# Separate pool and tag for the expert hidden-activation tile in the second phase of a two-attention, two-MoE kernel

A Trainium2 kernel in Tile, reviewed for correctness before it was run.

## The reference

~~~python
import numpy as np
import jax
import jax.numpy as jnp
def _softmax(x, axis=-1):
    return jax.nn.softmax(x, axis=axis)
def _gelu(x):
    return jax.nn.gelu(x, approximate=True)
def _silu(x):
    return jax.nn.silu(x)
def _sigmoid(x):
    return jax.nn.sigmoid(x)
def _layernorm(x, axis=-1, eps=1e-05):
    m = jnp.mean(x, axis=axis, keepdims=True)
    v = jnp.var(x, axis=axis, keepdims=True)
    return (x - m) / jnp.sqrt(v + eps)
def _scatter_add(tgt, idx, src, axis=0):
    return tgt.at[idx].add(src)
def _segment_sum(src, seg, n):
    return jax.ops.segment_sum(src, seg, n)
kernel_name = 'mk_hybrid_d1_jaxref_r8_fd0317'
def setup_inputs(seed: int=0):
    np.random.seed(seed)
    _w = jnp.asarray
    def _L0_attn_a_setup():
        import jax, jax.numpy as jnp
        import numpy as np
        HIDDEN = 512
        NH = 32
        NKV = 8
        HD = 128
        GS = 128
        BASE = 10000.0
        B, S = (2, 256)
        def _dequant(codes, scales):
            w = codes.astype(jnp.float32) - 8.0
            return w * jnp.repeat(scales, GS, axis=0)
        def _rope(x):
            s, d = (x.shape[2], x.shape[3])
            pos = jnp.arange(s, dtype=jnp.float32)
            inv_freq = 1.0 / BASE ** (jnp.arange(0, d, 2, dtype=jnp.float32) / d)
            f = pos[:, None] * inv_freq[None, :]
            cos = jnp.cos(f)[None, None]
            sin = jnp.sin(f)[None, None]
            xe = x[..., ::2]
            xo = x[..., 1::2]
            re = xe * cos - xo * sin
            ro = xo * cos + xe * sin
            return jnp.stack([re, ro], axis=-1).reshape(x.shape)
        key = jax.random.key(seed)
        ks = jax.random.split(key, 9)
        def codes(k, i, o):
            return jax.random.randint(k, (i, o), 0, 16, dtype=jnp.int32)
        def scales(k, i, o):
            return jax.random.uniform(k, (i // GS, o), dtype=jnp.float32) * 0.02
        return {'hidden_states': jax.random.normal(ks[0], (B, S, HIDDEN), jnp.float32), 'q_codes': codes(ks[1], HIDDEN, NH * HD), 'q_scales': scales(ks[2], HIDDEN, NH * HD), 'k_codes': codes(ks[3], HIDDEN, NKV * HD), 'k_scales': scales(ks[4], HIDDEN, NKV * HD), 'v_codes': codes(ks[5], HIDDEN, NKV * HD), 'v_scales': scales(ks[6], HIDDEN, NKV * HD), 'o_codes': codes(ks[7], NH * HD, HIDDEN), 'o_scales': scales(ks[8], NH * HD, HIDDEN)}
    _L0_attn_a_in = _L0_attn_a_setup()
    def _L0_attn_b_setup():
        import math
        import jax, jax.numpy as jnp
        import numpy as np
        D_MODEL = 512
        N_HEADS = 32
        N_KV_HEADS = 8
        D_HEAD = D_MODEL // N_HEADS
        GROUP = N_HEADS // N_KV_HEADS
        ROPE = dict(rope_theta=500000.0, factor=32.0, hi_freq_factor=4.0, lo_freq_factor=1.0, original_context_length=1024)
        def _rope_cos_sin(head_dim, pos, dtype):
            idx = jnp.arange(0, head_dim, 2, dtype=jnp.float32) / head_dim
            freq = 1.0 / (2.0 * math.pi) * ROPE['rope_theta'] ** (-idx)
            factor, lo, hi = (ROPE['factor'], ROPE['lo_freq_factor'], ROPE['hi_freq_factor'])
            L0 = ROPE['original_context_length']
            freq_low, freq_high = (lo / L0, hi / L0)
            freq_scaled = jnp.where(freq < freq_low, freq / factor, freq)
            smooth = jnp.clip((L0 * freq - lo) / (hi - lo), 0.0, 1.0)
            freq_smooth = (1.0 - smooth) * (freq / factor) + smooth * freq
            is_mid = (freq >= freq_low) & (freq <= freq_high)
            freq = jnp.where(is_mid, freq_smooth, freq_scaled)
            phase = 2.0 * math.pi * pos.astype(jnp.float32)[:, None] * freq[None, :]
            emb = jnp.concatenate([phase, phase], axis=-1)
            return (jnp.cos(emb).astype(dtype), jnp.sin(emb).astype(dtype))
        def _rotate_half(x):
            h = x.shape[-1] // 2
            return jnp.concatenate([-x[..., h:], x[..., :h]], axis=-1)
        key = jax.random.key(seed)
        ks = jax.random.split(key, 5)
        B, T = (1, 256)
        s = 0.02
        return {'resid': jax.random.normal(ks[0], (B, T, D_MODEL), jnp.float32), 'Wq': jax.random.normal(ks[1], (D_MODEL, D_MODEL), jnp.float32) * s, 'Wk': jax.random.normal(ks[2], (D_MODEL, N_KV_HEADS * D_HEAD), jnp.float32) * s, 'Wv': jax.random.normal(ks[3], (D_MODEL, N_KV_HEADS * D_HEAD), jnp.float32) * s, 'Wo': jax.random.normal(ks[4], (D_MODEL, D_MODEL), jnp.float32) * s}
    _L0_attn_b_in = _L0_attn_b_setup()
    def _L0_ffn_setup():
        import jax, jax.numpy as jnp
        import numpy as np
        N_EXPERTS = 8
        TOP_K = 2
        D_MODEL = 512
        RANK = 64
        key = jax.random.key(seed)
        k0, k1, k2, k3 = jax.random.split(key, 4)
        inputs = jax.random.normal(k0, (4, 256, D_MODEL), dtype=jnp.float32)
        gate_w = jax.random.normal(k1, (N_EXPERTS, D_MODEL), dtype=jnp.float32) * 0.02
        lora_A = jax.random.normal(k2, (N_EXPERTS, RANK, D_MODEL), dtype=jnp.float32) * 0.02
        lora_B = jax.random.normal(k3, (N_EXPERTS, D_MODEL, RANK), dtype=jnp.float32) * 0.02
        return {'inputs': inputs, 'gate_w': gate_w, 'lora_A': lora_A, 'lora_B': lora_B}
    _L0_ffn_in = _L0_ffn_setup()
    _d = {'L0_attn_a_hidden_states': _L0_attn_a_in['hidden_states'], 'L0_attn_a_q_codes': _L0_attn_a_in['q_codes'], 'L0_attn_a_q_scales': _L0_attn_a_in['q_scales'], 'L0_attn_a_k_codes': _L0_attn_a_in['k_codes'], 'L0_attn_a_k_scales': _L0_attn_a_in['k_scales'], 'L0_attn_a_v_codes': _L0_attn_a_in['v_codes'], 'L0_attn_a_v_scales': _L0_attn_a_in['v_scales'], 'L0_attn_a_o_codes': _L0_attn_a_in['o_codes'], 'L0_attn_a_o_scales': _L0_attn_a_in['o_scales'], 'L0_attn_b_Wq': _L0_attn_b_in['Wq'], 'L0_attn_b_Wk': _L0_attn_b_in['Wk'], 'L0_attn_b_Wv': _L0_attn_b_in['Wv'], 'L0_attn_b_Wo': _L0_attn_b_in['Wo'], 'L0_ffn_gate_w': _L0_ffn_in['gate_w'], 'L0_ffn_lora_A': _L0_ffn_in['lora_A'], 'L0_ffn_lora_B': _L0_ffn_in['lora_B']}
    _x0 = _d['L0_attn_a_hidden_states']
    _d['L0_attn_a_hidden_states'] = jax.random.normal(jax.random.fold_in(jax.random.key(seed), 1), (2, 512, 512), dtype=_x0.dtype)
    del _x0
    return _d
def reference(L0_attn_a_hidden_states, L0_attn_a_q_codes, L0_attn_a_q_scales, L0_attn_a_k_codes, L0_attn_a_k_scales, L0_attn_a_v_codes, L0_attn_a_v_scales, L0_attn_a_o_codes, L0_attn_a_o_scales, L0_attn_b_Wq, L0_attn_b_Wk, L0_attn_b_Wv, L0_attn_b_Wo, L0_ffn_gate_w, L0_ffn_lora_A, L0_ffn_lora_B):
    def _L0_attn_a_ref(hidden_states, q_codes, q_scales, k_codes, k_scales, v_codes, v_scales, o_codes, o_scales):
        import jax, jax.numpy as jnp
        import numpy as np
        HIDDEN = 512
        NH = 32
        NKV = 8
        HD = 128
        GS = 128
        BASE = 10000.0
        B, S = (2, 256)
        def _dequant(codes, scales):
            w = codes.astype(jnp.float32) - 8.0
            return w * jnp.repeat(scales, GS, axis=0)
        def _rope(x):
            s, d = (x.shape[2], x.shape[3])
            pos = jnp.arange(s, dtype=jnp.float32)
            inv_freq = 1.0 / BASE ** (jnp.arange(0, d, 2, dtype=jnp.float32) / d)
            f = pos[:, None] * inv_freq[None, :]
            cos = jnp.cos(f)[None, None]
            sin = jnp.sin(f)[None, None]
            xe = x[..., ::2]
            xo = x[..., 1::2]
            re = xe * cos - xo * sin
            ro = xo * cos + xe * sin
            return jnp.stack([re, ro], axis=-1).reshape(x.shape)
        b, s, _ = hidden_states.shape
        q = hidden_states @ _dequant(q_codes, q_scales)
        k = hidden_states @ _dequant(k_codes, k_scales)
        v = hidden_states @ _dequant(v_codes, v_scales)
        q = q.reshape(b, s, NH, HD).transpose(0, 2, 1, 3)
        k = k.reshape(b, s, NKV, HD).transpose(0, 2, 1, 3)
        v = v.reshape(b, s, NKV, HD).transpose(0, 2, 1, 3)
        q = _rope(q)
        k = _rope(k)
        rf = NH // NKV
        k = jnp.repeat(k, rf, axis=1)
        v = jnp.repeat(v, rf, axis=1)
        scale = HD ** (-0.5)
        causal = jnp.tril(jnp.ones((s, s), dtype=bool))
        mask = jnp.where(causal, 0.0, -jnp.inf).astype(q.dtype)
        scores = jnp.einsum('bhqd,bhkd->bhqk', q, k) * scale + mask[None, None]
        attn = jax.nn.softmax(scores, axis=-1)
        out = jnp.einsum('bhqk,bhkd->bhqd', attn, v)
        out = out.transpose(0, 2, 1, 3).reshape(b, s, NH * HD)
        return out @ _dequant(o_codes, o_scales)
    def _L0_attn_b_ref(resid, Wq, Wk, Wv, Wo):
        import math
        import jax, jax.numpy as jnp
        import numpy as np
        D_MODEL = 512
        N_HEADS = 32
        N_KV_HEADS = 8
        D_HEAD = D_MODEL // N_HEADS
        GROUP = N_HEADS // N_KV_HEADS
        ROPE = dict(rope_theta=500000.0, factor=32.0, hi_freq_factor=4.0, lo_freq_factor=1.0, original_context_length=1024)
        def _rope_cos_sin(head_dim, pos, dtype):
            idx = jnp.arange(0, head_dim, 2, dtype=jnp.float32) / head_dim
            freq = 1.0 / (2.0 * math.pi) * ROPE['rope_theta'] ** (-idx)
            factor, lo, hi = (ROPE['factor'], ROPE['lo_freq_factor'], ROPE['hi_freq_factor'])
            L0 = ROPE['original_context_length']
            freq_low, freq_high = (lo / L0, hi / L0)
            freq_scaled = jnp.where(freq < freq_low, freq / factor, freq)
            smooth = jnp.clip((L0 * freq - lo) / (hi - lo), 0.0, 1.0)
            freq_smooth = (1.0 - smooth) * (freq / factor) + smooth * freq
            is_mid = (freq >= freq_low) & (freq <= freq_high)
            freq = jnp.where(is_mid, freq_smooth, freq_scaled)
            phase = 2.0 * math.pi * pos.astype(jnp.float32)[:, None] * freq[None, :]
            emb = jnp.concatenate([phase, phase], axis=-1)
            return (jnp.cos(emb).astype(dtype), jnp.sin(emb).astype(dtype))
        def _rotate_half(x):
            h = x.shape[-1] // 2
            return jnp.concatenate([-x[..., h:], x[..., :h]], axis=-1)
        B, T, _ = resid.shape
        q = (resid @ Wq).reshape(B, T, N_HEADS, D_HEAD).transpose(0, 2, 1, 3)
        k = (resid @ Wk).reshape(B, T, N_KV_HEADS, D_HEAD).transpose(0, 2, 1, 3)
        v = (resid @ Wv).reshape(B, T, N_KV_HEADS, D_HEAD).transpose(0, 2, 1, 3)
        cos, sin = _rope_cos_sin(D_HEAD, jnp.arange(T), resid.dtype)
        cos = cos[None, None]
        sin = sin[None, None]
        q = q * cos + _rotate_half(q) * sin
        k = k * cos + _rotate_half(k) * sin
        qg = q.reshape(B, N_KV_HEADS, GROUP, T, D_HEAD)
        att = jnp.einsum('bhgqd,bhkd->bhgqk', qg.astype(jnp.float32), k.astype(jnp.float32)) / math.sqrt(D_HEAD)
        causal = jnp.tril(jnp.ones((T, T), dtype=bool))
        att = jnp.where(causal[None, None, None], att, -jnp.inf)
        probs = jax.nn.softmax(att, axis=-1).astype(resid.dtype)
        ctx = jnp.einsum('bhgqk,bhkd->bhgqd', probs, v)
        out = ctx.reshape(B, N_HEADS, T, D_HEAD).transpose(0, 2, 1, 3).reshape(B, T, D_MODEL)
        return out @ Wo
    def _L0_ffn_ref(inputs, gate_w, lora_A, lora_B):
        import jax, jax.numpy as jnp
        import numpy as np
        N_EXPERTS = 8
        TOP_K = 2
        D_MODEL = 512
        RANK = 64
        x = inputs.reshape(-1, inputs.shape[-1])
        T = x.shape[0]
        gate_probs = jax.nn.softmax(x @ gate_w.T, axis=-1)
        weights, sel = jax.lax.top_k(gate_probs, TOP_K)
        weights = weights / jnp.sum(weights, axis=-1, keepdims=True)
        w_full = jnp.zeros((T, N_EXPERTS), dtype=x.dtype).at[jnp.arange(T)[:, None], sel].add(weights)
        out = jnp.zeros((T, D_MODEL), dtype=x.dtype)
        for e in range(N_EXPERTS):
            y = x @ lora_A[e].T @ lora_B[e].T
            out = out + w_full[:, e:e + 1] * y
        return out.reshape(inputs.shape[:-1] + (D_MODEL,))
    x = L0_attn_a_hidden_states
    x = x + _L0_attn_a_ref(_layernorm(x, axis=-1), L0_attn_a_q_codes, L0_attn_a_q_scales, L0_attn_a_k_codes, L0_attn_a_k_scales, L0_attn_a_v_codes, L0_attn_a_v_scales, L0_attn_a_o_codes, L0_attn_a_o_scales)
    x = x + _L0_ffn_ref(_layernorm(x, axis=-1), L0_ffn_gate_w, L0_ffn_lora_A, L0_ffn_lora_B)
    x = x + _L0_attn_b_ref(_layernorm(x, axis=-1), L0_attn_b_Wq, L0_attn_b_Wk, L0_attn_b_Wv, L0_attn_b_Wo)
    x = x + _L0_ffn_ref(_layernorm(x, axis=-1), L0_ffn_gate_w, L0_ffn_lora_A, L0_ffn_lora_B)
    return x
_drawn_inputs = setup_inputs
def setup_inputs(seed=0):
    import zlib
    import numpy as np
    out = dict(_drawn_inputs(seed))
    spreads = {}
    factors = {'L0_attn_b_Wq': 8.0, 'L0_attn_b_Wk': 8.0}
    for name, (base, spread) in spreads.items():
        noise = np.random.default_rng([zlib.crc32(name.encode()), seed]).standard_normal(out[name].shape)
        drawn = base * np.exp(spread * noise) if base else spread * noise
        out[name] = jnp.asarray(drawn.astype(out[name].dtype))
    for name, factor in factors.items():
        out[name] = (out[name] * factor).astype(out[name].dtype)
    return out
~~~

## The kernel before

This version deadlocked:

~~~text
DeadlockException: Deadlock detected!
Tile we_f1_1_2_8327 (needed by I-8328, InstTensorCopy from kernel.py::423) is waiting for a slot of tag 'we' of pool 'we' (bufs=2); all of that tag's slots are held by we_f1_1_0_8290, we_f1_1_1_8300.
Tile hT_f1_1_8209 (needed by I-8236, InstTensorCopy from kernel.py::420) is waiting for a slot of tag 'xnT' of pool 'xnT' (bufs=2); all of that tag's slots are held by xnT_b_0_8093, xnT_f1_1_8084.
Tile tpk_b_0_0_8240 (needed by I-8241, InstMatmult from kernel.py::487) is waiting for a slot of tag 'x' of pool 'ps_x' (bufs=2); all of that tag's slots are held by ph_f1_1_0_8210, ph_f1_1_1_8237.
If the tiles on a line above must be live at the same time, raise bufs= for their tag or give some of them another tag.
  line 709, in kernel: with tile.TileContext(nc) as tc:
~~~

~~~python
from contextlib import ExitStack
import numpy as np
import concourse.bass as bass
import concourse.tile as tile
from concourse import mybir
from concourse.bass import ts
from concourse.masks import make_causal_mask, make_identity
from concourse._compat import with_exitstack
F32 = mybir.dt.float32
I32 = mybir.dt.int32
F32R = mybir.dt.float32r
AF = mybir.ActivationFunctionType
ALU = mybir.AluOpType
AX = mybir.AxisListType
PSUM = bass.MemoryType.PSUM
P = 128
B, S, DM = 2, 512, 512
NT = S // P
NC = DM // P
A_NH, A_NKV, A_HD = 32, 8, 128
A_G = A_NH // A_NKV
U = 512
B_NH, B_NKV, B_HD = 32, 8, 16
B_G = B_NH // B_NKV
STRIP = 32
NCH = B_NH // 4
NE, RANK = 8, 64
EPS = 1e-5
MASK = -1e30
@with_exitstack
def kernel_body(
    ctx: ExitStack,
    tc: tile.TileContext,
    x_in: bass.AP,
    q_codes: bass.AP,
    q_scales: bass.AP,
    k_codes: bass.AP,
    k_scales: bass.AP,
    v_codes: bass.AP,
    v_scales: bass.AP,
    o_codes: bass.AP,
    o_scales: bass.AP,
    wq_b: bass.AP,
    wkv_b: bass.AP,
    wo_b: bass.AP,
    gate_w: bass.AP,
    lora_a: bass.AP,
    lora_b: bass.AP,
    rope_a: bass.AP,
    rope_b: bass.AP,
    out: bass.AP,
):
    nc = tc.nc
    const = ctx.enter_context(tc.tile_pool(name="const", bufs=1))
    big = ctx.enter_context(tc.tile_pool(name="big", bufs=2))
    small = ctx.enter_context(tc.tile_pool(name="small", bufs=4))
    x = {}
    def load_x(which):
        for b in range(B):
            xb = big.tile([P, NT, DM], F32, tag="big", name=f"x_{which}_{b}")
            for t in range(NT):
                nc.sync.dma_start(xb[:, t, :], x_in[b, ts(t, P), :])
                x[b, t] = xb[:, t, :]
    load_x("a")
    ident = const.tile([P, P], F32, tag="ident", name="ident")
    make_identity(nc, ident)
    mask = const.tile([P, P], F32, tag="mask", name="mask")
    make_causal_mask(nc, mask, MASK)
    eps = const.tile([P, 1], F32, tag="eps", name="eps")
    nc.gpsimd.memset(eps, EPS)
    order = const.tile([P, NE], F32, tag="order", name="order")
    for e in range(NE):
        nc.gpsimd.memset(order[:, e : e + 1], float(NE - e))
    def norm_transposed(b, which, pool, tag, take=None):
        var = small.tile([P, NT, 2], F32, tag="mv", name=f"mv_{which}_{b}")
        for t in range(NT):
            st = small.tile([P, 6], F32, tag="st", name=f"st_{which}_{b}_{t}")
            nc.vector.bn_stats(st, x[b, t])
            nc.vector.bn_aggr(var[:, t, :], st)
        std = small.tile([P, NT], F32, tag="std", name=f"std_{which}_{b}")
        nc.scalar.activation(std, var[:, :, 1], AF.Sqrt, bias=eps)
        rstd = small.tile([P, NT], F32, tag="rstd", name=f"rstd_{which}_{b}")
        nc.vector.reciprocal(rstd, std)
        xT = None if take else xtp.tile([P, NC, S], F32, tag="xnT", name=f"xnT_{which}_{b}")
        for t in range(NT):
            xn = x[b, t] if take else lnp.tile([P, DM], F32, tag="xn", name=f"xn_{which}_{b}_{t}")
            nc.vector.tensor_scalar(
                xn, x[b, t], var[:, t, 0:1], rstd[:, t : t + 1], ALU.subtract, ALU.mult
            )
            pt = pool.tile([P, NC, P], F32, tag=tag, name=f"pxT_{which}_{b}_{t}")
            for c in range(NC):
                nc.tensor.transpose(pt[:, c, :], xn[:, ts(c, P)], ident)
            if take:
                take(t, pt)
            else:
                nc.scalar.copy(xT[:, :, ts(t, P)], pt)
        return xT
    with ExitStack() as actx:
        wpool = actx.enter_context(tc.tile_pool(name="w", bufs=4))
        wkvp = actx.enter_context(tc.tile_pool(name="wkv", bufs=2))
        xp = actx.enter_context(tc.tile_pool(name="xa", bufs=1))
        kvp = actx.enter_context(tc.tile_pool(name="kv", bufs=4))
        tabs = actx.enter_context(tc.tile_pool(name="tabs", bufs=1))
        rp = actx.enter_context(tc.tile_pool(name="rope", bufs=2))
        qtp = actx.enter_context(tc.tile_pool(name="qT", bufs=4))
        pp = actx.enter_context(tc.tile_pool(name="p", bufs=2))
        ptp = actx.enter_context(tc.tile_pool(name="pT", bufs=2))
        atp = actx.enter_context(tc.tile_pool(name="attnT", bufs=2))
        ps_mm = actx.enter_context(tc.tile_pool(name="ps_mm", bufs=2, space=PSUM))
        ps_sc = actx.enter_context(tc.tile_pool(name="ps_sc", bufs=2, space=PSUM))
        ps_tp = actx.enter_context(tc.tile_pool(name="ps_tp", bufs=2, space=PSUM))
        ps_o = actx.enter_context(tc.tile_pool(name="ps_o", bufs=2, space=PSUM))
        def own_scales(scales, rows, what):
            sc = rp.tile([P, P], F32, tag="own", name=f"rows_{what}")
            nc.sync.dma_start(sc[:rows], scales.rearrange("u (r d) -> (u r) d", d=P))
            tp = ps_tp.tile([P, P], F32, tag="tp", name=f"ps_s_{what}")
            nc.tensor.transpose(tp[:, :rows], sc[:rows], ident[:rows, :rows])
            own = tabs.tile([P, P], F32, tag=f"s{what}", name=f"s_{what}")
            nc.vector.tensor_copy(own[:, :rows], tp[:, :rows])
            return own
        def whole(codes, u, what, pool=wpool):
            cd = big.tile([P, NC * U], I32, tag="big", name=f"codes_{what}_{u}")
            nc.sync.dma_start(cd, codes[u])
            w = pool.tile([P, NC, U], F32R, tag="w", name=f"w_{what}_{u}")
            nc.scalar.activation(w.rearrange("p c n -> p (c n)"), cd, AF.Copy, bias=-8.0)
            return w
        def halves(src, hi, lo):
            nc.scalar.copy(hi, src)
            nc.vector.tensor_tensor(lo, src, hi.bitcast(F32), ALU.subtract)
        own = {
            "k": own_scales(k_scales, 2 * 4 * NC, "k"),
            "v": own_scales(v_scales, 2 * 4 * NC, "v"),
            "q": own_scales(q_scales, 8 * 4 * NC, "q"),
        }
        so = own_scales(o_scales, A_NH * NC, "o")
        tab = tabs.tile([P, 2, S], F32, tag="tab", name="tab")
        nc.sync.dma_start(tab, rope_a)
        tri = tabs.tile([P, S], F32, tag="tri", name="tri")
        nc.gpsimd.memset(tri[:, : S - P], 0.0)
        nc.gpsimd.tensor_copy(tri[:, S - P :], mask)
        xh, xl = {}, {}
        for b in range(B):
            xh[b] = xp.tile([P, NC, S], F32R, tag=f"xh{b}", name=f"xh_{b}")
            xl[b] = xp.tile([P, NC, S], F32R, tag=f"xl{b}", name=f"xl_{b}")
            norm_transposed(
                b, "a", ps_tp, "tp",
                lambda t, pt, b=b: halves(pt, xh[b][:, :, ts(t, P)], xl[b][:, :, ts(t, P)]),
            )
        acc = {b: xp.tile([P, NC, S], F32, tag=f"acc{b}", name=f"acc_{b}") for b in range(B)}
        def projected(kind, w, u, h, b, nm):
            r = rp.tile([P, S], F32, tag=f"r{kind}", name=f"r_{nm}")
            for c in range(NC):
                ps = ps_mm.tile([P, S], F32, tag="mm", name=f"ps_{nm}_{c}")
                nc.tensor.matmul(ps, w[:, c, ts(h, A_HD)], xh[b][:, c, :], start=True, stop=False)
                nc.tensor.matmul(ps, w[:, c, ts(h, A_HD)], xl[b][:, c, :], start=False, stop=True)
                n = (u * NC + c) * 4 + h
                s = own[kind][:, n : n + 1]
                if c == 0:
                    nc.scalar.activation(r, ps, AF.Copy, scale=s)
                else:
                    nc.vector.scalar_tensor_tensor(r, ps, s, r, ALU.mult, ALU.add)
                yield
            return r
        def rotated(dst, kind, w, u, h, b, nm):
            r = yield from projected(kind, w, u, h, b, nm)
            rs = rp.tile([P, S], F32, tag=f"rs{kind}", name=f"rs_{nm}")
            nc.vector.tensor_tensor(rs[0:64], r[64:128], tab[64:128, 1, :], ALU.mult)
            nc.vector.tensor_tensor(rs[64:128], r[0:64], tab[0:64, 1, :], ALU.mult)
            nc.gpsimd.tensor_tensor(r, r, tab[:, 0, :], ALU.mult)
            nc.gpsimd.tensor_tensor(dst, r, rs, ALU.add)
            yield
        def values_of(dst, w, u, h, b, nm):
            r = yield from projected("v", w, u, h, b, nm)
            tp = ps_tp.tile([P, NT, P], F32, tag="tp", name=f"tp_{nm}")
            for t in range(NT):
                nc.tensor.transpose(tp[:, t, :], r[:, ts(t, P)], ident)
            nc.scalar.copy(dst, tp)
            yield
        def softmaxed(prs, qT, kT, nm):
            for i in range(NT):
                n = (i + 1) * P
                if i % 2 == 0:
                    den = small.tile([P, 2], F32, tag="den", name=f"den_{nm}_{i}")
                sc = ps_sc.tile([P, S], F32, tag="sc", name=f"sc_{nm}_{i}")
                nc.tensor.matmul(sc[:, :n], qT[:, ts(i, P)], kT[:, :n], start=True, stop=True)
                nmx = small.tile([P, 1], F32, tag="nmx", name=f"nmx_{nm}_{i}")
                nc.vector.tensor_tensor_reduce(
                    sc[:, :n], sc[:, :n], tri[:, S - n :], -(A_HD**-0.5), 3e38,
                    ALU.add, ALU.min, nmx,
                )
                pr = pp.tile([P, n], F32, tag=f"p{i}", name=f"p_{nm}_{i}")
                nc.scalar.activation(
                    pr, sc[:, :n], AF.Exp, bias=nmx, scale=-1.0,
                    accum_out=den[:, i % 2 : i % 2 + 1],
                )
                prs.append(pr)
                if i % 2:
                    rden = small.tile([P, 2], F32, tag="rden", name=f"rden_{nm}_{i}")
                    nc.vector.reciprocal(rden, den)
                    for j in (i - 1, i):
                        nc.gpsimd.tensor_scalar(
                            prs[j], prs[j], rden[:, j % 2 : j % 2 + 1], 1.0, ALU.mult, ALU.mult
                        )
                yield
        def weighted(ah, al, prs, v, nm):
            pT = ptp.tile([P, NT, S], F32, tag="pT", name=f"pT_{nm}")
            for i in range(NT):
                tp = ps_tp.tile([P, NT, P], F32, tag="tp", name=f"tp_{nm}_{i}")
                for j in range(i + 1):
                    nc.tensor.transpose(tp[:, j, :], prs[i][:, ts(j, P)], ident)
                nc.scalar.copy(pT[:, 0 : i + 1, ts(i, P)], tp[:, 0 : i + 1, :])
                yield
            av = ps_tp.tile([P, S], F32, tag="tp", name=f"av_{nm}")
            for j in range(NT):
                nc.tensor.matmul(
                    av[:, j * P :], v[:, j, :], pT[:, j, j * P :], start=(j == 0), stop=(j == NT - 1)
                )
            halves(av, ah, al)
            yield
        def output(w, h, head, b, ah, al, nm):
            for n in range(NC):
                ps = ps_o.tile([P, S], F32, tag="o", name=f"ps_o_{nm}_{n}")
                nc.tensor.matmul(ps, w[:, h, ts(n, P)], ah, start=True, stop=False)
                nc.tensor.matmul(ps, w[:, h, ts(n, P)], al, start=False, stop=True)
                s, to = so[:, head * NC + n : head * NC + n + 1], acc[b][:, n, :]
                if head == 0:
                    nc.scalar.activation(to, ps, AF.Copy, scale=s)
                elif n == 0:
                    part = rp.tile([P, S], F32, tag="part", name=f"part_{nm}")
                    nc.scalar.activation(part, ps, AF.Copy, scale=s)
                    nc.gpsimd.tensor_tensor(to, to, part, ALU.add)
                else:
                    nc.vector.scalar_tensor_tensor(to, ps, s, to, ALU.mult, ALU.add)
                yield
        def in_turn(*stages):
            stages = list(stages)
            while stages:
                stages = [st for st in stages if next(st, stages) is not stages]
        kTs, vs, wkv = {}, {}, {}
        def keys_values(g):
            u, h = divmod(g, 4)
            if h == 0:
                wkv["k"] = whole(k_codes, u, "k", wkvp)
                wkv["v"] = whole(v_codes, u, "v", wkvp)
            for b in range(B):
                kTs[g, b] = kvp.tile([P, S], F32, tag="kT", name=f"kT_{g}_{b}")
                vs[g, b] = kvp.tile([P, NT, P], F32, tag="v", name=f"v_{g}_{b}")
                yield from rotated(kTs[g, b], "k", wkv["k"], u, h, b, f"k_{g}_{b}")
                yield from values_of(vs[g, b], wkv["v"], u, h, b, f"v_{g}_{b}")
        def some(stage, n):
            for _ in range(n):
                next(stage, None)
                yield
        in_turn(keys_values(0))
        units = [(g, b, h) for g in range(A_NKV) for b in range(B) for h in range(A_G)]
        wq, wo, qTs, prs, ats = {}, {}, {}, {}, {}
        for n in range(len(units) + 4):
            turn = []
            def at(lag):
                if 0 <= n - lag < len(units):
                    g, b, h = units[n - lag]
                    return (g, b, h, f"{g}_{b}_{h}")
            if at(3):
                g, b, h, nm = at(3)
                ats[g, b, h] = [
                    atp.tile([P, S], F32R, tag=f"a{k}", name=f"a{k}_{nm}") for k in "hl"
                ]
                turn.append(weighted(*ats[g, b, h], prs.pop((g, b, h)), vs[g, b], nm))
            if at(0):
                g, b, h, nm = at(0)
                if (b, h) == (0, 0):
                    wq[g] = whole(q_codes, g, "q")
                    wo[g] = whole(o_codes, g, "o")
                    more = keys_values(g + 1) if g + 1 < A_NKV else iter(())
                qTs[g, b, h] = qtp.tile([P, S], F32, tag="qT", name=f"qT_{nm}")
                turn.append(rotated(qTs[g, b, h], "q", wq[g], g, h, b, f"q_{nm}"))
            if at(4):
                g, b, h, nm = at(4)
                turn.append(output(wo[g], h, g * A_G + h, b, *ats.pop((g, b, h)), nm))
            if at(2):
                g, b, h, nm = at(2)
                prs[g, b, h] = []
                turn.append(softmaxed(prs[g, b, h], qTs.pop((g, b, h)), kTs[g, b], nm))
            turn.append(some(more, 3))
            in_turn(*turn)
        load_x("r")
        for b in range(B):
            for t in range(NT):
                tp = ps_tp.tile([P, NC, P], F32, tag="tp", name=f"px_{b}_{t}")
                for n in range(NC):
                    nc.tensor.transpose(tp[:, n, :], acc[b][:, n, ts(t, P)], ident)
                nc.vector.tensor_tensor(
                    x[b, t], x[b, t], tp.rearrange("p n f -> p (n f)"), ALU.add
                )
    xtp = ctx.enter_context(tc.tile_pool(name="xnT", bufs=2))
    w2 = ctx.enter_context(tc.tile_pool(name="w2", bufs=1))
    gw = w2.tile([P, NC, NE], F32, tag="gw", name="gw")
    nc.sync.dma_start(gw, gate_w)
    la = w2.tile([P, NC, NE * RANK], F32, tag="la", name="la")
    nc.sync.dma_start(la, lora_a.rearrange("(c p) n -> p c n", p=P))
    lb = w2.tile([P, NC, DM], F32, tag="lb", name="lb")
    nc.sync.dma_start(lb, lora_b.rearrange("(c p) n -> p c n", p=P))
    wq2 = w2.tile([P, NC, DM], F32, tag="wq2", name="wq2")
    nc.sync.dma_start(wq2, wq_b.rearrange("(c p) n -> p c n", p=P))
    wkv2 = w2.tile([P, NC, 256], F32, tag="wkv2", name="wkv2")
    nc.sync.dma_start(wkv2, wkv_b.rearrange("(c p) n -> p c n", p=P))
    wo2 = w2.tile([P, B_G, DM], F32, tag="wo2", name="wo2")
    for kh in range(2):
        for s in range(4):
            nc.sync.dma_start(
                wo2[s * STRIP + kh * B_HD : s * STRIP + (kh + 1) * B_HD, :, :],
                wo_b[ts(kh * 4 + s, B_G * B_HD), :].rearrange("(g d) n -> d g n", d=B_HD),
            )
    tabb = w2.tile([P, NT, 4, B_HD], F32, tag="tabb", name="tabb")
    nc.sync.dma_start(tabb, rope_b)
    tri = w2.tile([P, S], F32, tag="tri", name="tri")
    nc.gpsimd.memset(tri[:, : S - P], 0.0)
    nc.gpsimd.tensor_copy(tri[:, S - P :], mask)
    qpads = {
        (b, t): w2.tile([P, B_NH, STRIP], F32, tag=f"qpad{b}{t}", name=f"qpad_{b}_{t}")
        for b in range(B)
        for t in range(NT)
    }
    kpads = [w2.tile([P, B_NKV, STRIP], F32, tag=f"kpad{n}", name=f"kpad_{n}") for n in range(2)]
    vpads = [
        w2.tile([P, NT, 2, 4, STRIP], F32, tag=f"vpad{n}", name=f"vpad_{n}") for n in range(B)
    ]
    for pad in (*qpads.values(), *kpads, *vpads):
        nc.gpsimd.memset(pad, 0.0)
    for pad in kpads:
        nc.gpsimd.memset(pad[:, :, B_HD : B_HD + 1], -1.0)
    pick = w2.tile([P, B * NCH, 2, B * NCH], F32, tag="pick", name="pick")
    nc.gpsimd.memset(pick, 0.0)
    for n in range(B * NCH):
        nc.gpsimd.memset(pick[:, n, :, n : n + 1], 1.0)
    temps = ctx.enter_context(tc.tile_pool(name="temps", bufs=4))
    wep = ctx.enter_context(tc.tile_pool(name="we", bufs=2))
    gate = ctx.enter_context(tc.tile_pool(name="gate", bufs=1))
    bp = ctx.enter_context(tc.tile_pool(name="b", bufs=1))
    qtp = ctx.enter_context(tc.tile_pool(name="qT2", bufs=4))
    ptp = ctx.enter_context(tc.tile_pool(name="pT2", bufs=16))
    ps_sc = ctx.enter_context(tc.tile_pool(name="ps_sc2", bufs=4, space=PSUM))
    ps_nd = ctx.enter_context(tc.tile_pool(name="ps_nd", bufs=1, space=PSUM))
    ps_x = ctx.enter_context(tc.tile_pool(name="ps_x", bufs=2, space=PSUM))
    def norm_parts(b, which):
        var = small.tile([P, NT, 2], F32, tag="mv", name=f"mv_{which}_{b}")
        for t in range(NT):
            st = small.tile([P, 6], F32, tag="st", name=f"st_{which}_{b}_{t}")
            nc.vector.bn_stats(st, x[b, t])
            nc.vector.bn_aggr(var[:, t, :], st)
        std = small.tile([P, NT], F32, tag="std", name=f"std_{which}_{b}")
        nc.scalar.activation(std, var[:, :, 1], AF.Sqrt, bias=eps)
        rstd = small.tile([P, NT], F32, tag="rstd", name=f"rstd_{which}_{b}")
        nc.vector.reciprocal(rstd, std)
        yield
        xT = xtp.tile([P, NC, S], F32, tag="xnT", name=f"xnT_{which}_{b}")
        for t in range(NT):
            xn = temps.tile([P, DM], F32, tag="t", name=f"xn_{which}_{b}_{t}")
            nc.vector.tensor_scalar(
                xn, x[b, t], var[:, t, 0:1], rstd[:, t : t + 1], ALU.subtract, ALU.mult
            )
            pt = ps_x.tile([P, NC, P], F32, tag="x", name=f"pxT_{which}_{b}_{t}")
            for c in range(NC):
                nc.tensor.transpose(pt[:, c, :], xn[:, ts(c, P)], ident)
            nc.scalar.copy(xT[:, :, ts(t, P)], pt)
            yield
        return xT
    def experts(b, which, store):
        xT = yield from norm_parts(b, which)
        nm = f"{which}_{b}"
        def st(tag, n=1):
            return gate.tile([P, NT, n], F32, tag=tag, name=f"{tag}_{nm}")
        def each(a):
            return a.to_broadcast([P, NT, NE])
        lg = ps_x.tile([P, NT, NE], F32, tag="x", name=f"lg_{nm}")
        for t in range(NT):
            for c in range(NC):
                nc.tensor.matmul(
                    lg[:, t, :], xT[:, c, ts(t, P)], gw[:, c, :], start=(c == 0), stop=(c == NC - 1)
                )
        mx, pr, den, rden = st("gmx"), st("gp", NE), st("gden"), st("grden")
        nc.vector.tensor_reduce(mx, lg, AX.X, ALU.max)
        nc.vector.tensor_tensor(pr, lg, each(mx), ALU.subtract)
        nc.scalar.activation(pr, pr, AF.Exp)
        nc.vector.tensor_reduce(den, pr, AX.X, ALU.add)
        nc.vector.reciprocal(rden, den)
        nc.vector.tensor_tensor(pr, pr, each(rden), ALU.mult)
        yield
        best, hot = [], []
        left = pr
        for n in range(2):
            m, key, km, oh = st(f"m{n}"), st(f"key{n}", NE), st(f"km{n}"), st(f"oh{n}", NE)
            nc.vector.tensor_reduce(m, left, AX.X, ALU.max)
            nc.vector.tensor_tensor(key, left, each(m), ALU.is_equal)
            nc.vector.tensor_tensor(
                key, key, order.unsqueeze(1).to_broadcast([P, NT, NE]), ALU.mult
            )
            nc.vector.tensor_reduce(km, key, AX.X, ALU.max)
            nc.vector.tensor_tensor(oh, key, each(km), ALU.is_equal)
            best.append(m)
            hot.append(oh)
            if n == 0:
                left = st("left", NE)
                nc.vector.scalar_tensor_tensor(left, oh, -2.0, pr, ALU.mult, ALU.add)
        tot, rtot, w = st("tot"), st("rtot"), st("gw", NE)
        nc.vector.tensor_tensor(tot, best[0], best[1], ALU.add)
        nc.vector.reciprocal(rtot, tot)
        nc.vector.tensor_tensor(w, hot[0], hot[1], ALU.add)
        nc.vector.tensor_tensor(w, w, pr, ALU.mult)
        nc.vector.tensor_tensor(w, w, each(rtot), ALU.mult)
        hT = xtp.tile([P, NC, S], F32, tag="xnT", name=f"hT_{nm}")
        for er in range(NC):
            ph = ps_x.tile([P, S], F32, tag="x", name=f"ph_{nm}_{er}")
            for c in range(NC):
                nc.tensor.matmul(
                    ph, la[:, c, ts(er, P)], xT[:, c, :], start=(c == 0), stop=(c == NC - 1)
                )
                if c % 2:
                    yield
            nc.scalar.copy(hT[:, er, :], ph)
        for t in range(NT):
            we = wep.tile([P, NE, RANK], F32, tag="we", name=f"we_{nm}_{t}")
            nc.gpsimd.tensor_copy(we, w[:, t, :].unsqueeze(2).to_broadcast([P, NE, RANK]))
            wef = we.rearrange("p e r -> p (e r)")
            tp = ps_x.tile([P, NC, P], F32, tag="x", name=f"wT_{nm}_{t}")
            for er in range(NC):
                nc.tensor.transpose(tp[:, er, :], wef[:, ts(er, P)], ident)
            nc.vector.tensor_tensor(hT[:, :, ts(t, P)], hT[:, :, ts(t, P)], tp, ALU.mult)
            yield
        for t in range(NT):
            py = ps_x.tile([P, DM], F32, tag="x", name=f"py_{nm}_{t}")
            for c in range(NC):
                nc.tensor.matmul(
                    py, hT[:, c, ts(t, P)], lb[:, c, :], start=(c == 0), stop=(c == NC - 1)
                )
                if c % 2:
                    yield
            nc.vector.tensor_tensor(x[b, t], x[b, t], py, ALU.add)
            if store:
                nc.sync.dma_start(out[b, ts(t, P), :], x[b, t])
    def rope_heads(pad, ps, nh, t, first, nm):
        hd = B_HD // 2
        src = ps.rearrange("p (h d) -> p h d", d=B_HD)
        rc = temps.tile([P, B_NH, B_HD], F32, tag="t", name=f"rc_{nm}")
        rs = temps.tile([P, B_NH, B_HD], F32, tag="t", name=f"rs_{nm}")
        cos, sin = tabb[:, t, first : first + 1, :], tabb[:, t, first + 1 : first + 2, :]
        nc.vector.tensor_tensor(rc[:, :nh], src, cos.to_broadcast([P, nh, B_HD]), ALU.mult)
        for to, of in ((0, hd), (hd, 0)):
            nc.vector.tensor_tensor(
                rs[:, :nh, to : to + hd],
                src[:, :, of : of + hd],
                sin[:, :, to : to + hd].to_broadcast([P, nh, hd]),
                ALU.mult,
            )
        nc.gpsimd.tensor_tensor(pad[:, :, :B_HD], rc[:, :nh], rs[:, :nh], ALU.add)
    kTs = {}
    def projections(b):
        xT = yield from norm_parts(b, "b")
        kT = kTs[b] = bp.tile([P, 2, S], F32, tag=f"kT{b}", name=f"kT_b_{b}")
        v = vpads[b]
        for t in range(NT):
            nm = f"b_{b}_{t}"
            kpad = kpads[t % 2]
            pq = ps_x.tile([P, DM], F32, tag="x", name=f"pq_{nm}")
            for c in range(NC):
                nc.tensor.matmul(
                    pq, xT[:, c, ts(t, P)], wq2[:, c, :], start=(c == 0), stop=(c == NC - 1)
                )
                if c % 2:
                    yield
            rope_heads(qpads[b, t], pq, B_NH, t, 2, f"q{nm}")
            pkv = ps_x.tile([P, DM], F32, tag="x", name=f"pkv_{nm}")
            for c in range(NC):
                nc.tensor.matmul(
                    pkv[:, :256], xT[:, c, ts(t, P)], wkv2[:, c, :], start=(c == 0), stop=(c == NC - 1)
                )
            rope_heads(kpad, pkv[:, 0:128], B_NKV, t, 0, f"k{nm}")
            for kh in range(2):
                nc.scalar.copy(
                    v[:, t, kh, :, kh * B_HD : (kh + 1) * B_HD],
                    pkv[:, 128 + kh * 64 : 192 + kh * 64].rearrange("p (s d) -> p s d", d=B_HD),
                )
            yield
            tp = ps_x.tile([P, 2, P], F32, tag="x", name=f"tpk_{nm}")
            kf = kpad.rearrange("p h d -> p (h d)")
            for c in range(2):
                nc.tensor.transpose(tp[:, c, :], kf[:, ts(c, P)], ident)
            nc.scalar.copy(kT[:, :, ts(t, P)], tp)
            yield
    def transposed(b, g, which):
        qT = qtp.tile([P, 2, S], F32, tag="qT", name=f"qT_b_{b}_{g}_{which}")
        for kh in range(2):
            tp = ps_x.tile([P, NT, P], F32, tag="x", name=f"tpq_b_{b}_{g}_{kh}_{which}")
            ch = kh * B_G + g
            for t in range(NT):
                qf = qpads[b, t].rearrange("p h d -> p (h d)")
                nc.tensor.transpose(tp[:, t, :], qf[:, ts(ch, P)], ident)
            nc.scalar.copy(qT[:, kh, :], tp.rearrange("p t q -> p (t q)"))
        return qT
    items = [(0, 0), (0, 1), (1, 0), (0, 2), (1, 1), (0, 3), (1, 2), (1, 3)]
    STEPS, LEAD, HELD = 12, 15, 2
    qTm, qTp, nums, oNs = {}, {}, {}, {}
    den = ps_nd.tile([P, S], F32, tag="den", name="den_b")
    def maxima():
        for b, g in items:
            qT, kT = qTm.pop((b, g)), kTs[b]
            for i, khs in ((3, (0,)), (3, (1,)), (2, (0,)), (2, (1,)), (1, (0, 1)), (0, (0, 1))):
                n = (i + 1) * P
                for s in range(4):
                    sc = ps_sc.tile([P, S], F32, tag="sc", name=f"sc_b_{b}_{g}_{i}_{khs[0]}_{s}")
                    for m, kh in enumerate(khs):
                        nc.tensor.matmul(
                            sc[:, m * n : (m + 1) * n],
                            qT[s * STRIP : s * STRIP + B_HD, kh, ts(i, P)],
                            kT[s * STRIP : s * STRIP + B_HD, kh, :n],
                            start=True,
                            stop=True,
                        )
                    for m, kh in enumerate(khs):
                        one = sc[:, m * n : (m + 1) * n]
                        head = (kh * B_G + g) * 4 + s
                        nc.vector.tensor_tensor_reduce(
                            one, one, tri[:, S - n :], 1.0, -3e38, ALU.add, ALU.max,
                            qpads[b, i][:, head, B_HD : B_HD + 1],
                        )
                    yield
    due = []
    def probabilities():
        for b, g in items:
            qT, kT = qTp.pop((b, g)), kTs[b]
            pTs = {}
            for j, khs in ((0, (0,)), (0, (1,)), (1, (0,)), (1, (1,)), (2, (0, 1)), (3, (0, 1))):
                n = S - j * P
                for s in (2, 3, 0, 1):
                    st = ps_sc.tile([P, S], F32, tag="sc", name=f"st_b_{b}_{g}_{j}_{khs[0]}_{s}")
                    pT = ptp.tile([P, S], F32, tag="pT", name=f"pT_b_{b}_{g}_{j}_{khs[0]}_{s}")
                    for m, kh in enumerate(khs):
                        nc.tensor.matmul(
                            st[:, m * n : (m + 1) * n],
                            kT[s * STRIP : s * STRIP + B_HD + 1, kh, ts(j, P)],
                            qT[s * STRIP : s * STRIP + B_HD + 1, kh, j * P :],
                            start=True,
                            stop=True,
                        )
                    w = n * len(khs)
                    nc.scalar.activation(pT[:, :w], st[:, :w], AF.Exp)
                    diag = pT[:, :w].rearrange("p (m n) -> p m n", n=n)[:, :, :P]
                    nc.gpsimd.affine_select(
                        diag, diag, [[0, len(khs)], [1, P]], ALU.is_ge, 0.0,
                        base=0, channel_multiplier=-1,
                    )
                    for m, kh in enumerate(khs):
                        pTs[j, kh, s] = pT[:, m * n : (m + 1) * n]
                    if s == 1:
                        for kh in khs:
                            pT4 = [pTs.pop((j, kh, r)) for r in range(4)]
                            due.append(lambda a=(b, g, j, kh, pT4): weighted_b(*a))
                            due.append(lambda a=(b, g, j, kh, pT4): summed(*a))
                    yield
    def weighted_b(b, g, j, kh, pT):
        first, last = j == kh == 0, j == NT - 1 and kh == 1
        if first:
            nums[b, g] = ps_nd.tile([P, S], F32, tag="num", name=f"num_b_{b}_{g}")
        for s in range(4):
            nc.tensor.matmul(
                nums[b, g][ts(s, STRIP), j * P :], vpads[b][:, j, kh, s, :], pT[s],
                start=first, stop=last,
            )
        if last:
            oNs[b, g] = bp.tile([P, S], F32, tag=f"oN{b}{g}", name=f"oN_b_{b}_{g}")
            nc.scalar.copy(oNs[b, g], nums.pop((b, g)))
    def summed(b, g, j, kh, pT):
        one = pick[:, b * NCH + kh * B_G + g].rearrange("p r c -> p (r c)")
        for s in range(4):
            nc.tensor.matmul(
                den[ts(s, STRIP), j * P :], one, pT[s],
                start=j == kh == 0 and (b, g) == items[0],
                stop=j == NT - 1 and kh == 1 and (b, g) == items[-1],
            )
    def output_b(b):
        rden = temps.tile([P, S], F32, tag="t", name=f"rden_b_{b}")
        nc.vector.reciprocal(rden, den)
        yield
        for g in range(B_G):
            rb = temps.tile([P, S], F32, tag="t", name=f"rb_b_{b}_{g}")
            rows = [b * NCH + kh * B_G + g for kh in range(2) for _ in range(B_HD)]
            nc.vector.stream_shuffle(rb, rden, rows)
            nc.vector.tensor_tensor(oNs[b, g], oNs[b, g], rb, ALU.mult)
            yield
        for i in range(NT):
            po = ps_x.tile([P, DM], F32, tag="x", name=f"po_{b}_{i}")
            for g in range(B_G):
                nc.tensor.matmul(
                    po, oNs[b, g][:, ts(i, P)], wo2[:, g, :], start=(g == 0), stop=(g == B_G - 1)
                )
                if g % 2:
                    yield
            nc.vector.tensor_tensor(x[b, i], x[b, i], po, ALU.add)
    def run(*stages):
        stages = list(stages)
        while stages:
            stages = [st for st in stages if next(st, stages) is not stages]
    def chain(*stages):
        for st in stages:
            yield from st
    run(experts(0, "f1", False))
    run(experts(1, "f1", False), projections(0))
    side = projections(1)
    ms, ps = maxima(), probabilities()
    total = len(items) * STEPS
    col = 0.0
    for step in range(total + LEAD):
        for lead in (0, 2):
            k, at = divmod(step + lead, STEPS)
            if at == 0 and k < len(items) and (lead or step == 0):
                qTm[items[k]] = transposed(*items[k], "m")
        k, at = divmod(step - STEPS, STEPS)
        if at == 1 and 0 <= k < len(items):
            qTp[items[k]] = transposed(*items[k], "p")
        for _ in range(2):
            if step < total:
                next(ms)
            if LEAD <= step:
                next(ps)
        col += 4 / 3
        while col >= 1:
            col -= 1
            if len(due) > HELD:
                due.pop(0)()
        if len(due) > 16:
            due.pop(0)()
        for _ in range(2):
            next(side, None)
        if step == LEAD + 6 * STEPS + 2:
            while due:
                due.pop(0)()
            run(side)
            side = chain(output_b(0), experts(0, "f2", True))
    while due:
        due.pop(0)()
    run(side, chain(output_b(1), experts(1, "f2", True)))
def _rope_a():
    f4 = np.float32
    inv = (f4(1.0) / f4(10000.0) ** (np.arange(0, A_HD, 2, dtype=f4) / f4(A_HD))).astype(f4)
    f = np.arange(S, dtype=f4)[:, None] * inv[None, :]
    cos, sin = np.cos(f.astype(np.float64)).T, np.sin(f.astype(np.float64)).T
    c, s = np.concatenate([cos, cos]), np.concatenate([sin, -sin])
    return np.ascontiguousarray(np.stack([c, s], axis=1).astype(f4))
def _rope_b():
    f4 = np.float32
    theta, factor, hi, lo, length = f4(500000.0), f4(32.0), f4(4.0), f4(1.0), f4(1024.0)
    idx = np.arange(0, B_HD, 2, dtype=f4) / f4(B_HD)
    freq = (f4(1.0 / (2.0 * np.pi)) * theta ** (-idx)).astype(f4)
    low, high = f4(1.0 / 1024.0), f4(4.0 / 1024.0)
    scaled = np.where(freq < low, freq / factor, freq)
    smooth = np.clip((length * freq - lo) / (hi - lo), f4(0.0), f4(1.0))
    mid = (f4(1.0) - smooth) * (freq / factor) + smooth * freq
    freq = np.where((freq >= low) & (freq <= high), mid, scaled).astype(f4)
    phase = (f4(2.0 * np.pi) * np.arange(S, dtype=f4))[:, None] * freq[None, :]
    cos, sin = np.cos(phase.astype(np.float64)), np.sin(phase.astype(np.float64))
    c, s = np.concatenate([cos, cos], axis=1), np.concatenate([-sin, sin], axis=1)
    scale = B_HD**-0.5
    tab = np.stack([c, s, c * scale, s * scale], axis=1).astype(f4)
    return np.ascontiguousarray(tab.reshape(NT, P, 4, B_HD).transpose(1, 0, 2, 3))
def _codes_in(codes, split):
    a = codes.reshape(NC, P, -1, U)
    if split:
        a = a.reshape(NC, P, -1, 4, A_HD // 2, 2).swapaxes(4, 5)
    return a.reshape(NC, P, -1, U).transpose(2, 1, 0, 3).reshape(-1, P, NC * U)
def _scales_in(scales, split):
    a = scales
    if split:
        a = a.reshape(NC, -1, 4, A_HD // 2, 2).swapaxes(3, 4)
    return a.reshape(NC, -1, U).transpose(1, 0, 2).reshape(-1, NC * U)
def kernel(**inputs):
    import concourse.bacc as _bacc
    from concourse.bass_utils import run_bass_kernel_spmd as _run
    a = {name: np.asarray(v) for name, v in inputs.items()}
    pa, pb, pf = "L0_attn_a_", "L0_attn_b_", "L0_ffn_"
    laid = {"x": a[pa + "hidden_states"]}
    for w in "qkv":
        laid[w + "_codes"] = _codes_in(a[f"{pa}{w}_codes"], w != "v")
        laid[w + "_scales"] = _scales_in(a[f"{pa}{w}_scales"], w != "v")
    laid["o_codes"] = (
        a[pa + "o_codes"].reshape(A_NKV, A_G, P, DM).transpose(0, 2, 1, 3).reshape(A_NKV, P, A_G * DM)
    )
    laid["o_scales"] = a[pa + "o_scales"].reshape(A_NKV, A_G * DM)
    laid["wq_b"] = (
        a[pb + "Wq"].reshape(DM, 2, 4, B_G, B_HD).transpose(0, 1, 3, 2, 4).reshape(DM, DM)
    )
    laid["wkv_b"] = np.concatenate([a[pb + "Wk"], a[pb + "Wv"]], axis=1)
    laid["wo_b"] = a[pb + "Wo"]
    laid["gate_w"] = a[pf + "gate_w"].reshape(NE, NC, P).transpose(2, 1, 0)
    laid["lora_a"] = a[pf + "lora_A"].reshape(NE * RANK, DM).T
    laid["lora_b"] = a[pf + "lora_B"].transpose(0, 2, 1).reshape(NE * RANK, DM)
    laid["rope_a"] = _rope_a()
    laid["rope_b"] = _rope_b()
    nc = _bacc.Bacc("TRN2", target_bir_lowering=False, num_devices=1)
    arrays, args = {}, []
    for name, v in laid.items():
        v = np.ascontiguousarray(v)
        arrays[f"in_{name}_dram"] = v
        args.append(
            nc.dram_tensor(
                f"in_{name}_dram", v.shape, mybir.dt.from_np(v.dtype), kind="ExternalInput"
            ).ap()
        )
    args.append(nc.dram_tensor("out_0_dram", (B, S, DM), F32, kind="ExternalOutput").ap())
    with tile.TileContext(nc) as tc:
        kernel_body(tc, *args)
    r = _run(nc, [arrays], core_ids=[0])
    return r.results[0]["out_0_dram"]
~~~

## The change

The change removes a slot cycle in the second phase, where the expert stage and the second attention's projections run interleaved. The transposed hidden activations `hT` no longer draw from the two `xnT` slots that hold the normalised inputs of the two running stages. They get their own tag in the single-buffered pool `bp`, so the `ph` results in PSUM can always be copied out and the projections can go on.

~~~diff
--- before.py
+++ after.py
@@ -407,9 +407,9 @@
         nc.vector.reciprocal(rtot, tot)
         nc.vector.tensor_tensor(w, hot[0], hot[1], ALU.add)
         nc.vector.tensor_tensor(w, w, pr, ALU.mult)
         nc.vector.tensor_tensor(w, w, each(rtot), ALU.mult)
-        hT = xtp.tile([P, NC, S], F32, tag="xnT", name=f"hT_{nm}")
+        hT = bp.tile([P, NC, S], F32, tag="hT", name=f"hT_{nm}")
         for er in range(NC):
             ph = ps_x.tile([P, S], F32, tag="x", name=f"ph_{nm}_{er}")
             for c in range(NC):
                 nc.tensor.matmul(
~~~

## The check

The check is the build for the chip, then a run in the instruction-level simulator with its race detector on. The run must end, and the outputs must be finite and agree with the reference within bounds. The ways it can end:

A. it passes
B. a data race: two accesses to the same memory (SBUF, PSUM or DRAM) that nothing orders, a PSUM bank conflict among them
C. a semaphore race: a wait that different increments can meet, or an increment or clear that is not ordered with a wait and can change what the wait sees
D. deadlock or hang: instructions wait on each other for ever, whether the build finds the cycle, the simulator stops, or the run times out
E. NaN or inf turns up in an output or on the way
F. wrong values: finite, but they differ from the reference by more than the check allows
G. a read of memory that was never written or still holds another tile's data, or an access out of bounds
H. the build refuses the kernel: no space, an operand or instruction that the hardware rules do not allow, or a check of the builder such as low-precision accumulation
I. the chip stops the program with an error

## The review, before the run

**The old cycle.** In `run(experts(1, "f1", False), projections(0))`, three tiles wanted the two `xnT` slots: `xnT_f1_1`, `xnT_b_0` and `hT_f1_1`. With `hT` in `bp`, only the two inputs remain. `nc.scalar.copy(hT[:, er, :], ph)` can then run and free `ph`. The reported cycle is gone.

**Slots by program order** (a tag is safe if no more tiles than `bufs` are live at any point in code order):
- `hT`, one slot: `hT_f1_0` ends before `hT_f1_1` begins, because `run(experts(0, "f1", False))` completes first.
- `hT` in the tail: the side stage is replaced at step 15+72+2 = 89, and steps 90 to 110 give 21·2 = 42 advances. `output_b(0)` has 1+4+8 = 13 yields and `experts` has 5+1+8+4+8 = 26. That makes 39 yields, exhausted by the 40th advance. `hT_f2_0` is therefore finished before `experts(1, "f2", True)` starts, and the single-slot `gate` tags are safe for the same reason.
- `ps_x`, two slots: each stage holds at most one tile across a yield, and `transposed` opens one at a time. Safe.
- `temps`, `we`, `mv`: at most one or two live across yields. Safe.
- `pT`, sixteen slots: up to four groups of four tiles can be live. This is tight but unchanged.

**Space.** `hT` is `[P, NC, S]` F32, 4·512·4 = 8 KiB per partition. The old version took it from existing `xnT` slots; the new one adds it while `xtp` keeps both of its slots. Second-phase pools, in KiB per partition:
- `big` 2·8 = 16; `xnT` 2·8 = 16.
- `w2`: `la`, `lb`, `wq2`, `wo2` 32; `wkv2` 4; `gw` 0.125; `tabb` 1; `tri` 2; eight `qpad` 32; two `kpad` 2; two `vpad` 8; `pick` 2. Sum 83.1.
- `temps` 8; `we` 4.
- `bp`: two `kT` 8, eight `oN` 16, `hT` 8. Sum 32.
- `qT2` 4·4 = 16; `pT2` 16·2 = 32.
- `const` about 1.0; `small` 0.4 to 0.9; `gate` 1.0 to 1.2.

The total is 209.6 KiB unpadded and about 210.2 with small tiles padded. The Trainium skill's SBUF page gives 224 KiB active per trn2 partition, less a 16 KiB DMA-descriptor scratch, so about 208 usable. The layout is about 2 KiB over. The previous version needed about 202 and fitted.

Nothing can be discounted. The first-phase pools close with `actx`, but `const`, `big` and `small` are entered on the outer `ctx` and stay. All second-phase pools are on `ctx` too, so none is released before the end. The first phase adds up to about 205 KiB by the same method, so it fits under the same limit.

**PSUM.** `ps_sc2` 4 + `ps_nd` 2 + `ps_x` 2 = 8 banks. Exactly full, unchanged.

**Races.** No hand-written semaphores; Tile orders every access to `hT` from copy through multiply to matmul. `den` is read mid-accumulation by `nc.vector.reciprocal(rden, den)`, but ordered against the later matmuls.

**Numerics.** `hT` keeps its shape and dtype, so the arithmetic is unchanged. One doubt: at step 90 the `den` rows of item (1,3) are still zero, so `rden_b_0` contains inf there. `stream_shuffle` selects only rows 0 to 7 for batch 0, so it reaches no output. A simulator check on intermediates could object, but only if the build succeeds.

**Uninitialised reads.** All four `er` blocks of `hT` are written before the multiply. The pads and `pick` are memset.

Least trust: `hT = bp.tile([P, NC, S], F32, tag="hT", name=f"hT_{nm}")`, for the 8 KiB it adds to a nearly full SBUF.

A 9%, B 1%, C 1%, D 4%, E 3%, F 2%, G 1%, H 78%, I 1%

Forecast: H

## The result

The version was refused by the build.

~~~text
ValueError: Not enough space for pool "pT2" with 32 kb per partition, max_allocated=0 in MemoryType.SB. There was 29.625 kb per partition left
  Pool allocated at kernel.py:341
  line 710, in kernel: kernel_body(tc, *args)
~~~

## The repair

A later version passed the same check. Against the failing version:

~~~diff
--- before.py
+++ after.py
@@ -338,7 +338,7 @@
     gate = ctx.enter_context(tc.tile_pool(name="gate", bufs=1))
     bp = ctx.enter_context(tc.tile_pool(name="b", bufs=1))
     qtp = ctx.enter_context(tc.tile_pool(name="qT2", bufs=4))
-    ptp = ctx.enter_context(tc.tile_pool(name="pT2", bufs=16))
+    ptp = ctx.enter_context(tc.tile_pool(name="pT2", bufs=12))
     ps_sc = ctx.enter_context(tc.tile_pool(name="ps_sc2", bufs=4, space=PSUM))
     ps_nd = ctx.enter_context(tc.tile_pool(name="ps_nd", bufs=1, space=PSUM))
     ps_x = ctx.enter_context(tc.tile_pool(name="ps_x", bufs=2, space=PSUM))
@@ -499,7 +499,7 @@
         return qT
     items = [(0, 0), (0, 1), (1, 0), (0, 2), (1, 1), (0, 3), (1, 2), (1, 3)]
     STEPS, LEAD, HELD = 12, 15, 2
-    qTm, qTp, nums, oNs = {}, {}, {}, {}
+    qTm, qTp, nums, oNs, dens = {}, {}, {}, {}, {}
     den = ps_nd.tile([P, S], F32, tag="den", name="den_b")
     def maxima():
         for b, g in items:
@@ -571,15 +571,21 @@
             nc.scalar.copy(oNs[b, g], nums.pop((b, g)))
     def summed(b, g, j, kh, pT):
         one = pick[:, b * NCH + kh * B_G + g].rearrange("p r c -> p (r c)")
+        start = j == kh == 0 and (b, g) in (items[0], items[6])
+        stop = j == NT - 1 and kh == 1 and (b, g) in (items[5], items[7])
         for s in range(4):
             nc.tensor.matmul(
-                den[ts(s, STRIP), j * P :], one, pT[s],
-                start=j == kh == 0 and (b, g) == items[0],
-                stop=j == NT - 1 and kh == 1 and (b, g) == items[-1],
+                den[ts(s, STRIP), j * P :], one, pT[s], start=start, stop=stop
             )
+        if stop:
+            dens[b] = bp.tile([P, S], F32, tag=f"dens{b}", name=f"dens_b_{b}")
+            if b == 0:
+                nc.vector.tensor_scalar_max(dens[b], den, 1e-30)
+            else:
+                nc.vector.tensor_tensor(dens[b], dens[0], den, ALU.add)
     def output_b(b):
         rden = temps.tile([P, S], F32, tag="t", name=f"rden_b_{b}")
-        nc.vector.reciprocal(rden, den)
+        nc.vector.reciprocal(rden, dens[b])
         yield
         for g in range(B_G):
             rb = temps.tile([P, S], F32, tag="t", name=f"rb_b_{b}_{g}")
~~~

## Which parts matter

Each of these was run through the same check:

- only the part of the repair at lines 502 to 502 (from `qTm, qTp, nums, oNs = {}, {}, {}, {}`) of the failing version: was refused by the build, as before
- the repair without its part at lines 341 to 341 (from `ptp = ctx.enter_context(tc.tile_pool(name="pT2", bufs=16))`) of the failing version: was refused by the build, as before

## Why

The added line is `hT = bp.tile([P, NC, S], F32, tag="hT", name=f"hT_{nm}")`. In the version before, `hT` drew from the two existing `xnT` slots and cost no memory of its own. Now it has a tag of its own in `bp`, while `xtp` keeps `bufs=2`. The price is 4·512·4 bytes, which is 8 KiB per partition.

The pool named by the tool is the last SBUF pool the kernel enters, `ptp = ctx.enter_context(tc.tile_pool(name="pT2", bufs=16))`. Its tiles are `[P, S]` F32, 2 KiB each, so sixteen slots need 32 KiB. The message says 29.625 kb were left, a shortage of 2.375 kb. The pool itself was not changed; it is merely where the space ran out.

Without the 8 KiB for `hT`, 37.625 would have been left and `pT2` would have fitted with 5.625 to spare. The earlier error fits this. The deadlock was reported at `with tile.TileContext(nc) as tc:`, where scheduling happens. The space error is reported at `kernel_body(tc, *args)`, before that point. The earlier version had therefore got past the space check.

The part of the repair that removes the fault is `bufs=16` to `bufs=12` on `pT2`. It brings the pool to 24 KiB. The repair also adds two tiles to `bp`, `dens0` and `dens1`, each `[P, S]` F32 and 2 KiB:

| Version | Left for `pT2` (KiB) | Needed (KiB) | Result |
|---|---|---|---|
| failing | 29.625 | 32 | refused, short 2.375 |
| full repair | 25.625 | 24 | fits, 1.625 spare |
| repair without the `bufs` change | 25.625 | 32 | short 6.375 |

The 25.625 is computed from the printed message, not printed itself. The runs of parts agree. The repair without the part at line 341 was still refused, and so was the part at line 502 alone, which only adds an empty dictionary `dens`.

Lowering `bufs` is a cure, not a silencing. It lowers what the kernel asks for, and the later version passed the whole check with twelve slots. That passing version also keeps `hT` in `bp`, so the reported slot cycle did not come back.

The changes to `summed`, `dens` and `output_b` do nothing to cure this message; they make the space problem 4 KiB worse. They split the denominator sum into two groups. They also save one SBUF tile per batch: the first is `den` clamped with `nc.vector.tensor_scalar_max(dens[b], den, 1e-30)`, the second is the sum of that tile and the second group's `den`. In the code order of the failing version, which was never run, `den` is read in mid-accumulation, when some rows would still be zero, and reciprocals of them are taken.

The evidence does not settle whether that would have failed the check once the build succeeded. The only part of the repair that the message printed calls for is line 341: 24 KiB against 29.625 left. That was not run by itself, and whether it would pass the rest of the check is open.

## On a chip

The build makes no program, so nothing reaches a chip. The limit is not arbitrary: the Trainium skill's SBUF page gives 224 KiB active per partition and about 208 usable after the DMA-descriptor scratch, and this layout comes to about 210. What would happen if it were forced into the scratch is not shown.

## The review in hindsight

The review forecast H, and the cause was the one it named. The deciding step was to treat the change as an addition of memory: "The old version took it from existing `xnT` slots; the new one adds it while `xtp` keeps both of its slots." It then added up every SBUF pool that is live in the second phase, which gave 209.6 KiB, or about 210.2 padded, against about 208.

The message bears the sum out. Taking off the 32 KiB of `pT2`, the review's padded figure leaves about 178.2 for the other pools. Subtracting 29.625 from 208 gives 178.375.

It also checked which pools are released and found that none of the second-phase pools are, so no saving could be hoped for from a release.

One note was left looser than it needed to be: "`pT`, sixteen slots: up to four groups of four tiles can be live. This is tight but unchanged." The passing version builds and runs with twelve, so this was the slack in the layout, not a tight spot. The doubt about zero rows in `den` points at code the repair later rewrote, but no run shows that it would have failed.

## What to carry to other kernels

Moving a tile out of a shared tag into a tag of its own to break a slot cycle turns reuse into new memory when the old tag keeps its slots: add its bytes per partition, times `bufs`, to the sum of all pools live at that point before calling it a fix. On trn2 compare that sum with the roughly 208 KiB usable per partition, not with 224. A space error can name a pool that was not touched, as here, so look for what grew and for a pool whose `bufs` can be lowered to pay for it, and check again that the lowered tag does not bring a new slot cycle.
